# A change to a kernel

A Trainium2 kernel in raw Bass. Each change is traced through the code before it is run; then its result is given, and at the end why.

## The inputs

From the reference program:

~~~python
kernel_name = 'mk_xattn_seq_d1_seqx_r2_027cd3'
~~~

The reference program's inputs, by name, type and shape:

~~~text
x: float32 [8, 224, 512]
ctx_1024: float32 [8, 750, 512]
mask_BxS_bf0: bool [8, 224]
L0_xattn_sa_wqkv: float32 [512, 1536]
L0_xattn_sa_wproj: float32 [512, 512]
L0_xattn_sa_bproj: float32 [512]
L0_xattn_ed_wkv: float32 [512, 1024]
L0_xattn_ed_wq: float32 [512, 512]
L0_xattn_ed_wproj: float32 [512, 512]
L0_xattn_ed_bproj: float32 [512]
L0_xattn_ff_w1: float32 [512, 2048]
L0_xattn_ff_b1: float32 [2048]
L0_xattn_ff_w2: float32 [2048, 512]
L0_xattn_ff_b2: float32 [512]
L0_xattn_ln1_g: float32 [512]
L0_xattn_ln1_b: float32 [512]
L0_xattn_ln2_g: float32 [512]
L0_xattn_ln2_b: float32 [512]
L0_xattn_ln3_g: float32 [512]
L0_xattn_ln3_b: float32 [512]
~~~

## The kernel

This version passes the check below. Parts that the changes do not touch are left out, as marked.

~~~python
from contextlib import ExitStack
import concourse.bass as bass
from concourse import mybir
ALU = mybir.AluOpType
ACT = mybir.ActivationFunctionType
AX_X = mybir.AxisListType.X
F32 = mybir.dt.float32
F32R = mybir.dt.float32r
U8 = mybir.dt.uint8
P = 128
LN_EPS = 1e-5
CTX_TILES = 6
MASKED = -1e30
HI, LO = 0, 1
PASSES = ((HI, HI), (HI, LO), (LO, HI))
class WeightSplitter:
    def __init__(self, units, stage, landed, hi_done, lo_done):
        self.units, self.stage, self.landed = units, stage, landed
        self.hi_done, self.lo_done = hi_done, lo_done
    def load(self, sp, first=0, last=None):
        depth = len(self.stage)
        for n, (src, _, _) in list(enumerate(self.units))[first:last]:
            if n >= depth:
                sp.wait_ge(self.lo_done, n - depth + 1)
            sp.dma_start(self.stage[n % depth], src).then_inc(self.landed[n % depth], 16)
    def round_hi(self, act, n):
        depth = len(self.stage)
        _, dst, view = self.units[n]
        act.wait_ge(self.landed[n % depth], 16 * (n // depth + 1))
        act.copy(dst[:, HI], view(self.stage[n % depth])).then_inc(self.hi_done, 1)
    def keep_lo(self, eng, n):
        _, dst, view = self.units[n]
        eng.wait_ge(self.hi_done, n + 1)
        eng.tensor_tensor(dst[:, LO], view(self.stage[n % len(self.stage)]), dst[:, HI].bitcast(F32),
                          ALU.subtract).then_inc(self.lo_done, 1)
def stored(tile):
    return tile
def by_heads(tile):
    return tile.rearrange("p k (g j d) -> p (k g) j d", j=4, d=32)
def weight_halves(src, dst, interleave=None):
    src = src.rearrange("(k p) n -> p k n", p=P)
    if interleave is None:
        return [(src[:, 2 * h:2 * h + 2], dst[:, :, 2 * h:2 * h + 2], stored) for h in range(2)]
    return [(src[:, 2 * h:2 * h + 2],
             dst[:, :, 2 * h:2 * h + 2].rearrange("p s k (g d j) -> p s (k g) j d", g=4, d=interleave), by_heads)
            for h in range(2)]
class LayerNorm:
    def __init__(self, name, sem, sb, part, tiles, neg_half, offset):
        self.part, self.tiles, self.neg_half = part, tiles, neg_half
        self.rstd = sb(f"{name}_rstd", [part, tiles], F32, offset)
        self.var_eps = sb(f"{name}_var_eps", [part, tiles], F32, offset + 32)
        self.mean_var = sb(f"{name}_mean_var", [part, tiles, 2], F32, offset + 64)
        self.stats = sb(f"{name}_stats", [part, tiles + 1, 6], F32, offset + 64 + 32 * -(-tiles // 4))
        self.stats_done = sem(f"{name}_stats_done")
        self.aggr_done = sem(f"{name}_aggr_done")
        self.eps_done = sem(f"{name}_eps_done")
        self.rstd_done = sem(f"{name}_rstd_done")
        self.xhat_done = sem(f"{name}_xhat_done")
    def statistics(self, dve, t, src):
        dve.bn_stats(self.stats[:, t, :], src).then_inc(self.stats_done, 1)
    def variance(self, dve, r):
        n = self.tiles
        dve.wait_ge(self.stats_done, r * n + n)
        dve.memset(self.stats[:, n, :], 0.0)
        for t in range(n):
            dve.bn_aggr(self.mean_var[:, t, :], self.stats[:, t, :]).then_inc(self.aggr_done, 1)
        dve.wait_ge(self.aggr_done, r * n + n)
        dve.tensor_scalar(self.var_eps[:], self.mean_var[:, :, 1], LN_EPS, None, ALU.add).then_inc(self.eps_done, 1)
    def inverse_root(self, pool, r):
        pool.wait_ge(self.eps_done, r + 1)
        pool.tensor_tensor(self.rstd[:], self.var_eps[:], self.neg_half[0:self.part, 0:self.tiles],
                           ALU.pow).then_inc(self.rstd_done, 1)
    def normalise(self, eng, r, t, src, dst):
        if t == 0:
            eng.wait_ge(self.rstd_done, r + 1)
        eng.tensor_scalar(dst, src, self.mean_var[:, t, 0:1], self.rstd[:, t:t + 1],
                          ALU.subtract, ALU.mult).then_inc(self.xhat_done, 1)
class Banks:
    def __init__(self, plan, psum, read):
        self.psum, self.read = psum, read
        self.place, used, taken = {}, [0, 0], [-1, -1]
        keys = [self.key(item) for item in plan]
        ends = {key: n for n, key in enumerate(keys)}
        for key in keys:
            if key is not None and key not in self.place:
                bank = taken.index(min(taken))
                self.place[key] = bank, used[bank]
                used[bank] += 1
                taken[bank] = ends[key]
    @staticmethod
    def key(item):
        stage, name = item[:2]
        if stage == "sa":
            return item if name in ("Q", "K", "V", "P", "R", "Y") else None
        if name == "T":
            return item[:5]
        return item[:4] if name in ("K", "V", "E") else None
    def bank(self, key):
        return self.place[key][0]
    def wait_free(self, pe, key):
        bank, n = self.place[key]
        if n > 0:
            pe.wait_ge(self.read[bank], n)
    def wait_psum(self, eng, key):
        bank, n = self.place[key]
        eng.wait_ge(self.psum[bank], n + 1)
    def wait_read(self, eng, key):
        bank, n = self.place[key]
        eng.wait_ge(self.read[bank], n + 1)
def split_exactly(pool, one, hi, lo, src, hi_done, count):
    pool.tensor_tensor(hi, src, one[:].to_broadcast(list(src.shape)), ALU.mult).then_inc(hi_done, 1)
    pool.wait_ge(hi_done, count)
    return pool.tensor_tensor(lo, src, hi.bitcast(F32), ALU.subtract)
def product(pe, acc, lhs, rhs):
    steps = [(k, a, b) for k in range(4) for a, b in PASSES]
    for n, (k, a, b) in enumerate(steps):
        mm = pe.matmul(acc, lhs(a, k), rhs(b, k), start=n == 0, stop=n == len(steps) - 1)
    return mm
FIRST_ROUNDED = {0: (3,), 2: (4,), 3: (5,), 5: (6,), 7: (7, 8, 9), 9: (10,), 11: (11, 12, 13), 13: (14,), 15: (15,)}
NEXT_ROUNDED = {5: (0,), 7: (1,), 8: (2,), 9: (3,), 11: (4,), 13: (5,), 15: (6, 7)}
def feed_forward(nc, top, cn, at, ps, weights, ctx_tokens, x, ff_w1, ff_b1, ff_w2, ff_b2, ed_bproj, ln_params, next_weights,
                 x_cols, cols, ffn_out):
    B, T, C = x.shape
    FF = ff_w1.shape[1]
    KT, HT, CH = C // P, FF // P, FF // C
    TOK = 2 * P
    HALVES = B * T // TOK
    RING = HT // 2
    groups = [(0,)] + [(h, h + 1) for h in range(1, HALVES, 2)]
    LAST = len(groups) - 1
    tiles = [[2 * h + t for h in halves for t in range(2)] for halves in groups]
    TILES = 2 * HALVES
# ... lines 133 to 135 left out
    def sem(name):
        return top.enter_context(nc.semaphore("ff_" + name))
    def sb(name, shape, dt, offset):
        return at("ff_" + name, shape, dt, offset)
# ... lines 140 to 169 left out
    FFN = len(units)
# ... lines 171 to 174 left out
    def place(h):
        return slice(TOK * ((h + 1) % 2), TOK * ((h + 1) % 2) + TOK)
    def tokens(g):
        return place(0) if g == 0 else slice(0, 2 * TOK)
    def width(g):
        return TOK * len(groups[g])
    def rounded_behind(g, m):
        if g == LAST:
            return [FFN + u for u in NEXT_ROUNDED.get(m, ())]
        return FIRST_ROUNDED.get(m, ()) if g == 0 else ()
    def load_x(sp, h):
        if h > 0:
            sp.wait_ge(ln.xhat_done, 2 * h)
        sp.dma_start(xin[:], x_rows[h]).then_inc(x_landed, 16)
    def store_columns(sp, h):
        sp.wait_ge(cols_written, h + 1)
        sp.dma_start(col_halves[h], xcol).then_inc(cols_stored, 16)
    def store_result(sp, n):
        sp.wait_ge(y_done, n + 1)
        sp.dma_start(ffn_rows[n], y[:, n % 2]).then_inc(y_stored[n % 2], 16)
# ... lines 195 to 221 left out
    def last_store(sp):
        for n in tiles[LAST]:
            store_result(sp, n)
# ... lines 225 to 248 left out
        def prepare(h):
            for k in range(KT):
                act.wait_ge(xT_psum, KT * h + (k | 1) + 1)
                if k == 0 and h > 0:
                    act.wait_ge(cols_written, h + 1)
                act.activation(xT_f32[:, k, place(h)], ps_x[:, k], ACT.Identity, bias=cn["columns"][:, 5 * KT + k:5 * KT + k + 1],
                               scale=cn["columns"][:, 4 * KT + k:4 * KT + k + 1]).then_inc(xf_ready, 1)
# ... lines 256 to 275 left out
    def add_bias(dve, n, t):
        dve.wait_ge(y_psum, n + 1)
        if n >= 2:
            dve.wait_ge(y_stored[n % 2], 16 * (n // 2))
        dve.tensor_tensor(y[:, n % 2], ps_y[t], bias[:], ALU.add).then_inc(y_done, 1)
    def vector(dve):
        def normalise(h):
            dve.wait_ge(x_landed, 16 * h + 16)
            for t in range(2):
                ln.statistics(dve, t, xin[:, t])
            ln.variance(dve, h)
            if h > 0:
                dve.wait_ge(cols_stored, 16 * h)
            for t in range(2):
                ln.normalise(dve, h, t, xin[:, t], xhat[:, t])
        def copy_columns(h):
            dve.wait_ge(xT_psum, KT * h + KT)
            if h == 0:
                dve.wait_ge(xf_ready, KT)
            dve.tensor_copy(xcol, ps_x).then_inc(cols_written, 1)
        def split(h, tiles_of):
            for k in tiles_of:
                dve.wait_ge(xf_ready, KT * h + k + 1)
                dve.tensor_copy(xT[:, HI, k, place(h)], xT_f32[:, k, place(h)]).then_inc(xhi_done, 1)
                dve.wait_ge(xhi_done, KT * h + k + 1)
                dve.tensor_tensor(xT[:, LO, k, place(h)], xT_f32[:, k, place(h)], xT[:, HI, k, place(h)].bitcast(F32),
                                  ALU.subtract).then_inc(xlo_done, 1)
# ... lines 303 to 331 left out
    def last_add(dve):
        for t, n in enumerate(tiles[LAST]):
            add_bias(dve, n, t)
# ... lines 335 to 348 left out
        def transposes(h):
            if h > 0:
                pe.wait_ge(xf_ready, KT * h)
                pe.wait_ge(cols_written, h)
            for k in range(KT):
                for t in range(2):
                    if k == 0:
                        pe.wait_ge(ln.xhat_done, 2 * h + t + 1)
                    mm = pe.transpose(ps_x[:, k, P * t:P * (t + 1)], xhat[:, t, P * k:P * (k + 1)], cn["ident"][:])
                mm.then_inc(xT_psum, 1)
# ... lines 359 to 381 left out
            following = groups[g + 1] if g < LAST else ()
            every, middle = range(2 * len(halves)), 2
            hidden(g, 0)
            hidden(g, 1)
            result(pe, g, 0, every)
            hidden(g, 2)
            if following:
                transposes(following[0])
            result(pe, g, 1, every)
            hidden(g, 3)
            result(pe, g, 2, every[0:middle])
            if following:
                transposes(following[1])
            result(pe, g, 2, every[middle:])
            if following:
                result(pe, g, 3, every)
    def last_result(pe):
        result(pe, LAST, CH - 1, range(len(tiles[LAST])))
        pe.wait_ge(y_done, TILES - 2)
    return Stage(sync, gpsimd, scalar, vector, tensor, last={"tensor": last_result, "vector": last_add, "sync": last_store}, done={
        "weights": (ws.lo_done, len(units)), "hidden": (hlo_done, HT * len(groups)), "results": (y_done, TILES),
        "stored_0": (y_stored[0], 8 * TILES), "stored_1": (y_stored[1], 8 * TILES)})
def xattn_kernel(nc, x, ctx_in, mask, wqkv, wproj, bproj, ed_wkv, ed_wq, ed_wproj, ed_bproj,
                 ff_w1, ff_b1, ff_w2, ff_b2, ln1_g, ln1_b, ln2_g, ln2_b, ln3_g, ln3_b, out):
    B, T, C = x.shape
    FF = ff_w1.shape[1]
    KT = C // P
    ffn_out = nc.dram_tensor("ffn_out", (B * T, C), F32, kind="Internal").ap()
    res_out = nc.dram_tensor("res_out", (B, T, C), F32, kind="Internal").ap()
    q2_out = nc.dram_tensor("q2_out", (B, 2, KT, P, T), F32, kind="Internal").ap()
    col_rows = nc.dram_tensor("x_cols", (KT, P, B * T), F32, kind="Internal").ap()
    x_cols = col_rows.rearrange("k p (b t) -> b p k t", t=T)
    with ExitStack() as top:
        cn = {
            "ident": top.enter_context(nc.sbuf_tensor("ident", [P, P], F32)),
            "columns": top.enter_context(nc.sbuf_tensor("columns", [P, 6 * KT + FF // P], F32)),
            "one": top.enter_context(nc.sbuf_tensor("one", [P, 1], F32)),
            "neg_half": top.enter_context(nc.sbuf_tensor("neg_half", [P, 8], F32)),
            "ident_ready": top.enter_context(nc.semaphore("ident_ready")),
        }
        w_a, w_b = (top.enter_context(nc.sbuf_tensor(f"w_{n}", [P, 2, KT, C], F32R)) for n in "ab")
        ctx_tokens = top.enter_context(nc.sbuf_tensor("ctx_tokens", [P, CTX_TILES, C], F32))
        ctx_landed = top.enter_context(nc.semaphore("ctx_landed"))
        cols = {"tile": ctx_tokens[:, 0:2].rearrange("p a c -> p (a c)")[:, 0:KT * T].rearrange("p (k t) -> p k t", k=KT),
                "dram": col_rows, "landed": top.enter_context(nc.semaphore("cols_landed"))}
        base = nc.sbuf_base
        def at(name, shape, dt, offset):
            return nc.alloc_sbuf_tensor_at(name, shape, dt, offset=base + offset)
        w_c = at("w_c", [P, 2, KT, C], F32R, 22528)
        w_d = at("w_d", [P, 2, KT, C], F32R, 88064)
        ctx_ln = LayerNorm("ctx_ln", lambda n: top.enter_context(nc.semaphore(n)), at,
                           ctx_in.shape[1] // CTX_TILES, CTX_TILES, cn["neg_half"], 87616)
        sa_weights = {"q": w_a, "k": w_b, "v": w_c, "p": w_d}
        sources = {"q": wqkv[:, 0:C], "k": wqkv[:, C:2 * C], "v": wqkv[:, 2 * C:3 * C], "p": wproj}
        next_weights = [u for n in "qkvp" for u in weight_halves(sources[n], sa_weights[n], 32 if n in "qk" else None)]
        pair = top.enter_context(nc.psum_tensor("ps_pair", [P, 2, 512], F32))
        ps = [pair[:, 0], pair[:, 1], *(top.enter_context(nc.psum_tensor(f"ps_{i}", [P, 512], F32))[:] for i in range(2, 8))]
        ff = feed_forward(nc, top, cn, at, {"pair": pair[:], "all": ps}, [w_a, w_b, w_c, w_d], ctx_tokens, x, ff_w1, ff_b1, ff_w2,
                          ff_b2, ed_bproj, (ln1_g, ln1_b, ln2_g, ln2_b, ln3_g, ln3_b), next_weights, x_cols, cols, ffn_out)
        plan = plan_attention(B)
        banks = Banks(plan, *([top.enter_context(nc.semaphore(f"acc_{n}{i}")) for i in range(2)] for n in ("psum", "read")))
        sa = self_attention(nc, top, cn, at, ps, banks, [i[1:] for i in plan if i[0] == "sa"], sa_weights, ctx_tokens, ctx_landed,
                            ctx_ln, ctx_in, x, x_cols, cols, mask, bproj, ed_wq, ed_wkv, ff, ffn_out, res_out, q2_out)
        ca = cross_attention(nc, top, cn, at, ps, banks, [i[1:] for i in plan if i[0] == "ca"], w_a, w_b, ctx_tokens, ctx_landed,
                             ctx_ln, sa, ctx_in, ed_wproj, res_out, q2_out, out)
        with nc.Block() as block:
            @block.sync
            def _(sp):
                ff.sync(sp)
                for stage, *item in plan:
                    if stage != "ff":
                        (sa if stage == "sa" else ca).sync(sp, tuple(item))
                    else:
                        ff.last["sync"](sp)
                sp.wait_ge(*ca.done["stored"])
            @block.gpsimd
            def _(pool):
                ff.gpsimd(pool)
                for stage, *item in plan:
                    if stage != "ff":
                        (sa if stage == "sa" else ca).gpsimd(pool, tuple(item))
            @block.scalar
            def _(act):
                ff.scalar(act)
                for stage, *item in plan:
                    if stage != "ff":
                        (sa if stage == "sa" else ca).scalar(act, tuple(item))
            @block.vector
            def _(dve):
                ff.vector(dve)
                for stage, *item in plan:
                    if stage != "ff":
                        (sa if stage == "sa" else ca).vector(dve, tuple(item))
                    else:
                        ff.last["vector"](dve)
            @block.tensor
            def _(pe):
                ff.tensor(pe)
                for stage, *item in plan:
                    if stage != "ff":
                        (sa if stage == "sa" else ca).tensor(pe, tuple(item))
                    else:
                        ff.last["tensor"](pe)
NEXT_CONTEXT = [(-2, 6), (-1, 4), (-1, 5)]
NEXT_MEASURED = {1: (0,), 2: (1,), 7: (2,), 9: (3,), 10: (4, 5)}
NEXT_NORMALISED = {12: (0, 1), 13: (2,), 14: (3,), 15: (4, 5)}
BEFORE, BEHIND = 0, 1
def turned(m, a):
    return ("T", 0, m, a)
def turned_rest(m, a):
    return ("T_rest", 0, m, a)
def keys_of(G, a):
    return [("K", G, a, part) for part in range(2)]
def values_of(t):
    return [("V", 0, t, part) for part in range(2)]
def scores_of(first, last):
    return [("score", 0, u) for u in range(first, last)]
FIRST_IN_TURN = ("score", 0, 0)
EARLY = {
    (-10, BEHIND): [("pad",)],
    (-2, BEHIND): [turned(0, 0)],
    (-1, BEFORE): [turned_rest(0, 0)],
    (-1, BEHIND): [turned(1, 0)],
    (0, BEFORE): [turned_rest(1, 0)],
    (0, BEHIND): [turned(2, 0)],
    (1, BEFORE): [turned_rest(2, 0)],
    (1, BEHIND): [turned(3, 0)],
    (2, BEFORE): [turned_rest(3, 0), ("context", 1, 0)],
    (2, BEHIND): [turned(0, 1)],
    (3, BEFORE): [turned_rest(0, 1), turned(1, 1), ("K", 0, 0, 0)],
    (4, BEFORE): [turned_rest(1, 1), ("K", 0, 0, 1), turned(2, 1)],
    (4, BEHIND): [("K_rest", 0, 0), turned_rest(2, 1)],
    (5, BEHIND): [turned(3, 1), ("context", 1, 1)],
    (6, BEFORE): [turned_rest(3, 1), ("queries", 0), *values_of(0)],
    (7, BEFORE): keys_of(0, 1),
    (9, BEHIND): [("K_rest", 0, 1)],
    (11, BEHIND): values_of(1),
    (13, BEHIND): [("statistics", 1, 0), ("statistics", 1, 1)],
    (14, BEHIND): [("statistics", 1, 2), ("statistics", 1, 3)],
    (15, BEHIND): [*keys_of(1, 0), ("statistics", 1, 4), ("statistics", 1, 5), ("K_rest", 1, 0), *keys_of(1, 1), ("K_rest", 1, 1),
                   ("queries", 1), ("ones",), ("weights",)],
}
def plan_attention(B):
    other = plan_cross_attention(B)
    start = other.index(FIRST_IN_TURN)
    early = [item for slot in EARLY.values() for item in slot]
    assert set(early) >= set(other[:start])
    items = []
    for item in plan_self_attention(B):
        if item[0] == "other_stage":
            items += [("ca",) + o for o in EARLY.get(item[1:], ())]
        else:
            items.append(("sa",) + item)
    behind = items.index(("sa", "T_split", 0, 1)) + 1
    items[behind:behind] = [("ff", "last")]
    return items + [("ca",) + o for o in other[start:]]
class Stage:
    def __init__(self, sync, gpsimd, scalar, vector, tensor, last=None, done=None):
        self.sync, self.gpsimd, self.scalar, self.vector, self.tensor = sync, gpsimd, scalar, vector, tensor
        self.last = last
        self.done = done
    def wait(self, eng, *names):
        for name in names:
            what, n = self.done[name]
            if name in ("outputs", "queries", "values"):
                what.wait_psum(eng, n)
            else:
                eng.wait_ge(what, n)
LAG = 2
ROUNDED = "TRQKY"
FILLS = {0: [("Y", -2, 1)], 1: [("Y", -2, 2)], 2: [("V", 0, 0)], 3: [("V", 0, 1)], 4: [("Y", -2, 3)], 5: [("P", -1, 0)],
         6: [("Q", 1, 0)], 7: [("P", -1, 1)], 8: [("K", 1, 0)], 9: [("Q", 1, 1)], 10: [("K", 1, 1)], 11: [("Q", 1, 2)],
         12: [("K", 1, 2), ("R", -1, 0)], 13: [("Q", 1, 3), ("R", -1, 1)], 14: [("K", 1, 3)], 15: [("Y", -1, 0)]}
LAST_FILLS = {0: [("Y", -2, 1)], 1: [("Y", -2, 2)], 2: [("Y", -2, 3)], 4: [("P", -1, 0)], 5: [("P", -1, 1)],
              10: [("R", -1, 0), ("R", -1, 1)], 12: [("Y", -1, 0)], 13: [("Y", -1, 1)], 14: [("Y", -1, 2), ("Y", -1, 3)]}
Y_WEIGHTS = [3, 5]
FIRST_FILLS = {0: [("Q", 0, 2)], 1: [("K", 0, 2)], 2: [("Q", 0, 3)], 3: [("K", 0, 3)]}
def plan_self_attention(B):
    def after(name, b, m):
        read = [] if name == "P" else [(name + "_read", b, m)]
        rest = {"P": [("P_add", b, m)], "V": [], "R": [("R_split", b, m)]}.get(name, [("split", name, b, m)])
        if (name, m) == ("P", 1):
            rest += [("variance", b), ("finish", b)]
        if (name, m) == ("Y", 3):
            rest.append(("store_queries", b))
        return read, rest
    slots = 16 * B + 16
    NEXT_STATISTICS = {16 * (B - 1) + i: t for i, t in NEXT_MEASURED.items()}
    NEXT_NORMALISE = {16 * (B - 1) + i: t for i, t in NEXT_NORMALISED.items()}
    NEXT_WEIGHTS = [16 * (B - 1) + i for i in (-1, 0, 3, 4)]
    reads, rests = ({n: [] for n in range(slots + 4)} for _ in range(2))
    items = [("start",)]
    for m in range(2):
        items += [("T", 0, m), ("T_split", 0, m)]
    items.append(("load_columns", 1))
    for name, m in (("Q", 0), ("K", 0), ("Q", 1), ("K", 1), ("V", 0), ("V", 1)):
        read, rest = after(name, 0, m)
        items += [(name, 0, m)] + read + rest
        if (name, m) == ("K", 1):
            items.append(("masks", 0))
    for n in range(slots):
        b, i = n // 16, n % 16
        if b < B:
            items.append(("score", n))
        if 0 <= n - LAG < 16 * B:
            items.append(("prob", n - LAG))
        items += reads[n]
        if b < B:
            items.append(("exp", n))
        if (n - LAG) % 4 == 2 and 0 <= n - LAG < 16 * B:
            items.append(("recip", (n - LAG) // 4))
        items += rests[n]
        G = (n - LAG - 4) // 4
        if (n - LAG) % 4 == 0 and 0 <= G < 4 * B:
            items.append(("value", G))
            reads[n + 1].append(("sums_read", G))
            rests[n + 1].append(("scale", G))
            reads[n + 2].append(("scale_hi", G))
            rests[n + 2].append(("scale_lo", G))
        if b >= B - 1:
            items.append(("other_stage", n - 16 * B, BEFORE))
        if n < 4:
            fill = FIRST_FILLS[n]
        else:
            fill = [(name, b + d, m) for name, d, m in (FILLS[i] if b < B else LAST_FILLS.get(i, []))
                    if 0 <= b + d < B and not (name == "V" and b == 0)]
        for name, c, m in fill:
            items.append((name, c, m))
            read, rest = after(name, c, m)
            reads[n + 1] += read
            rests[n + 1] += rest
        if b + 1 < B:
            if i in (3, 4):
                items.append(("T", b + 1, i - 3))
                rests[n + 1].append(("T_split", b + 1, i - 3))
            if i == 6 and b + 2 < B:
                items.append(("load_columns", b + 2))
            if i == 14:
                items.append(("masks", b + 1))
        normalised = (10, 11) if b < B else (9, 9)
        items += [("normalise", b - 1, t) for t in range(2) if i == normalised[t] and 0 <= b - 1 < B]
        if i == 11 and 0 <= b - 1 < B:
            items.append(("store", b - 1))
        if n in Y_WEIGHTS:
            u = Y_WEIGHTS.index(n)
            items.append(("round_y", u))
            rests[n + 1].append(("keep_y", u))
        if n == Y_WEIGHTS[-1] + 2:
            items.append(("stage_next",))
        if b < B and i in (12, 15):
            items.append(("load_residual" if i == 12 else "add_bias", b))
        if b < B and i == 15:
            items.append(("load_ffn", b))
        if n in NEXT_WEIGHTS:
            u = NEXT_WEIGHTS.index(n)
            items.append(("round_next", u))
            rests[n + 1].append(("keep_next", u))
        if (b - B, i) in NEXT_CONTEXT:
            items.append(("next_context", NEXT_CONTEXT.index((b - B, i))))
        items += [("next_statistics", t) for t in NEXT_STATISTICS.get(n, ())]
        items += [("next_normalise", t) for t in NEXT_NORMALISE.get(n, ())]
        if b >= B - 1:
            items.append(("other_stage", n - 16 * B, BEHIND))
    return items
def self_attention(nc, top, cn, at, ps, banks, plan, w, ctx_tokens, ctx_landed, ctx_ln, ctx_in, x, x_cols, cols, mask, bproj,
                   ed_wq, ed_wkv, ff, ffn_out, res_out, q2_out):
    B, T, C = x.shape
    KT = C // P
    H, HD, GH = 16, 32, 4
    TQ = T // 2
    SCALE = float(C) ** -0.5
    STACK = {"Q": (HI, LO, HI), "K": (HI, HI, LO)}
    KS = 3 * HD
    STACKED = 16 * 3
    TILES = 3
    def sem(name):
        return top.enter_context(nc.semaphore("sa_" + name))
    def sb(name, shape, dt, offset):
        return at("sa_" + name, shape, dt, offset)
    res = sb("res", [TQ, 2, C], F32, 153600)
    wy = sb("w_y", [P, 2, KT, C], F32R, 104448)
    fin = sb("fin", [TQ, 2, C], F32, 132096)
    bias = sb("bias", [TQ, C], F32, 136192)
    rhat = sb("rhat", [TQ, 2, C], F32, 128000)
    xT = sb("xT", [P, 2, KT, T], F32R, 6144)
    rT = sb("rT", [P, 2, KT, T], F32R, 120832)
    f32 = sb("f32", [P, TILES, C], F32, 0)
    rows = sb("rows", [P, 2, 2, 2, T], F32R, 13312)
    stack = {n: sb(f"{n}_stack", [KS, H, T], F32R, offset) for n, offset in (("Q", 38912), ("K", 53248))}
    v = sb("v", [TQ, 2, C], F32, 138240)
    prob = sb("prob", [TQ, 4, TQ + T], F32, 67584)
    probT = sb("probT", [P, 8, T + TQ], F32, 72960)
    maxes = sb("maxes", [TQ, 4, 2], F32, 87296)
    sums = sb("sums", [TQ, 2, 2, GH], F32, 87328)
    inv = sb("inv", [TQ, 2, GH], F32, 87392)
    rinv = sb("rinv", [TQ, 2, 2, P], F32, 149504)
    rinv_T = sb("rinv_T", [P, 2, T], F32, 151552)
    of = sb("of", [P, 2, T], F32, 157696)
    oT = sb("oT", [P, 2, KT, T], F32R, 142336)
    yT = sb("yT", [P, 2, KT, T], F32R, 159488)
    mask_u8 = sb("mask_u8", [TQ, T], U8, 22272)
    causal = sb("causal", [TQ, 2, T], F32, 20480)
    masks = sb("masks", [TQ, 2, 2, T], F32, 83712)
    tin = cols["tile"]
    ctx = ctx_tokens[0:ctx_in.shape[1] // CTX_TILES]
    ps_s, ps_t, ps_o, ps_acc = ps[0:2], ps[2:4], ps[4:6], ps[6:8]
    ln2 = LayerNorm("ln2", sem, sb, TQ, 2, cn["neg_half"], 87424)
    mask_landed, res_landed, fin_landed, bias_landed = (
        sem(n) for n in ("mask_landed", "res_landed", "fin_landed", "bias_landed"))
    stacked = {n: [sem(f"{n}_stacked{m}") for m in range(KT)] for n in "QK"}
    causal_ready, mask_ready, mask_half, masks_ready, bias_added = (
# ... lines 693 to 715 left out
    def bank(item):
        return banks.bank(("sa",) + item)
    def wait_psum(eng, item):
        banks.wait_psum(eng, ("sa",) + item)
    def wait_read(eng, item):
        banks.wait_read(eng, ("sa",) + item)
    def wait_tile_read(eng, item):
        i, n = tile[item]
        eng.wait_ge(tile_read[i], n + 1)
    def wait_tile_free(eng, item):
        i, n = tile[item]
        if n > 0:
            eng.wait_ge(tile_read[i], n)
    def f_tile(item):
        t = f32[:, tile[item][0]]
        return t[:, 0:2 * T].rearrange("p (k t) -> p k t", k=2) if item[0] in "TR" else t[:, 0:T]
    def rounded(item, half):
        name, b, m = item
        if name in ("T", "R"):
            return (xT if name == "T" else rT)[:, half, 2 * m:2 * m + 2, :]
        return yT[:, half, m, :] if name == "Y" else rows[:, "QK".index(name), half, m % 2, :]
    ffn_tokens = ffn_out.rearrange("(b t) c -> b t c", b=B)
    def tokens(a, b):
        return a[b].rearrange("(t p) c -> p t c", p=TQ)
    def load_mask(sp, b):
        sp.dma_start(mask_u8[:], mask[b].partition_broadcast(TQ)).then_inc(mask_landed, 16)
    def load_residual(sp, b):
        sp.dma_start(res[:], tokens(x, b)).then_inc(res_landed, 16)
    def load_ffn(sp, b):
        sp.dma_start(fin[:], tokens(ffn_tokens, b)).then_inc(fin_landed, 16)
# ... lines 746 to 803 left out
    def gpsimd(pool, item):
# ... lines 805 to 812 left out
        if name == "split":
            _, n, b, m = item
            wait_read(pool, item[1:])
            G = KT * b + m
# ... lines 817 to 850 left out
    def scalar(act, item):
# ... lines 852 to 861 left out
        if name == "sums_read":
            G = item[1]
            act.wait_ge(o_psum, G + 1)
            act.copy(rinv_T[:, G % 2], ps_o[G % 2][:, T:2 * T]).then_inc(rinvT_done, 1)
        if name == "scale_hi":
            G = item[1]
# ... lines 868 to 877 left out
        if name == "T":
# ... lines 879 to 885 left out
            ins.then_inc(t_read, 1)
        if name not in ("Q_read", "K_read", "V_read", "R_read", "Y_read"):
            return
        name, item = name[0], (name[0],) + item[1:]
# ... lines 890 to 910 left out
    def vector(dve, item):
        name = item[0]
        if name == "masks":
            b = item[1]
            dve.wait_ge(mask_landed, 16 * (b + 1))
            if b >= 2:
                dve.wait_ge(max_done, 16 * (b - 1))
            dve.tensor_scalar(masks[:, b % 2, 0], mask_u8[:], MASKED, None, ALU.mult).then_inc(mask_ready, 1)
        if name == "score":
            n = item[1]
            dve.wait_ge(s_psum, n + 1)
            if n % H == 0:
                dve.wait_ge(masks_ready, n // H + 1)
            for q in range(2):
                ins = dve.tensor_tensor_reduce(
                    prob[:, n % 4, TQ * q:TQ + T * q], ps_s[n % 2][0:TQ, T * q:T * q + TQ * (q + 1)],
                    masks[:, (n // H) % 2, q, 0:TQ * (q + 1)], -1.0, 3e38, ALU.add, ALU.min,
                    maxes[:, n % 4, q:q + 1])
            ins.then_inc(max_done, 1)
        if name == "prob":
            n = item[1]
            dve.wait_ge(t_psum, n + 1)
            dve.tensor_copy(probT[0:TQ, n % 8], ps_t[n % 2][0:TQ, 0:T + TQ]).then_inc(probT_done, 1)
        if name == "recip":
            G = item[1]
            dve.wait_ge(exp_done, GH * (G + 1))
            dve.reciprocal(inv[:], sums[:, G % 2]).then_inc(inv_done, 1)
            dve.wait_ge(inv_done, G + 1)
            dve.tensor_copy(rinv[:, G % 2].rearrange("p q (j d) -> p q j d", d=HD),
                            inv[:].unsqueeze(3).to_broadcast([TQ, 2, GH, HD])).then_inc(recip_done, 1)
        if name == "scale":
            G = item[1]
            dve.wait_ge(rinvT_done, G + 1)
            if G >= 2:
                dve.wait_ge(olo_done, G - 1)
            dve.tensor_tensor(of[:, G % 2], ps_o[G % 2][:, 0:T], rinv_T[:, G % 2], ALU.mult)\
                .then_inc(of_done, 1)
        if name == "scale_lo":
            G = item[1]
            dve.wait_ge(ohi_done, G + 1)
            dve.tensor_tensor(oT[:, LO, G % KT], of[:, G % 2], oT[:, HI, G % KT].bitcast(F32),
                              ALU.subtract).then_inc(olo_done, 1)
        if name in ("T_split", "R_split"):
            what = (name[0],) + item[1:]
            if what[0] == "T":
                dve.wait_ge(t_read, 2 * what[1] + what[2] + 1)
                if what[1] > 0 and what[2] == 0:
                    wait_psum(dve, last_of_x[what[1] - 1])
            else:
                wait_read(dve, what)
                if what[1] > 0 and what[2] == 0:
                    wait_psum(dve, ("Y", what[1] - 1, KT - 1))
            dve.tensor_copy(rounded(what, HI), f_tile(what)).then_inc(thi_done, 1)
            dve.wait_ge(thi_done, thi_count[what])
            dve.tensor_tensor(rounded(what, LO), f_tile(what), rounded(what, HI).bitcast(F32),
                              ALU.subtract).then_inc(tile_read[tile[what][0]], 1)
        if name == "keep_y":
            ws.keep_lo(dve, item[1])
        if name == "P_add":
            _, b, t = item
            what = ("P", b, t)
            if t == 0:
                dve.wait_ge(bias_added, 2 * (b + 1))
            wait_psum(dve, what)
            dve.tensor_tensor(res[:, t], ps_acc[bank(what)][0:TQ, :], res[:, t], ALU.add)\
                .then_inc(banks.read[bank(what)], 1)
            wait_read(dve, what)
            ln2.statistics(dve, t, res[:, t])
        if name == "variance":
            ln2.variance(dve, item[1])
        if name == "normalise":
            _, b, t = item
            if b > 0 and t == 0:
                wait_psum(dve, ("R", b - 1, 1))
            ln2.normalise(dve, b, t, res[:, t], rhat[:, t])
        if name == "next_statistics":
            t = item[1]
            if t % 2 == 0:
                dve.wait_ge(first_landed[t // 2], 16)
            ctx_ln.statistics(dve, t, ctx[:, t])
            if t == CTX_TILES - 1:
                ctx_ln.variance(dve, 0)
    ident = cn["ident"][0:TQ, 0:TQ]
    def tensor(pe, item):
        name = item[0]
        if name == "score":
            n = item[1]
            b, h = n // H, n % H
            if h % GH == 0:
                for q in "QK":
                    pe.wait_ge(stacked[q][h // GH], STACKED * (b + 1))
            if n >= 2:
                pe.wait_ge(max_done, n - 1)
            for q in range(2):
                mm = pe.matmul(ps_s[n % 2][0:TQ, T * q:T * q + TQ * (q + 1)],
                               stack["Q"][:, h, TQ * q:TQ * (q + 1)], stack["K"][:, h, 0:TQ * (q + 1)],
                               start=True, stop=True)
            mm.then_inc(s_psum, 1)
        if name == "prob":
            n = item[1]
            pe.wait_ge(exp_done, n + 1)
            if n >= 2:
                pe.wait_ge(probT_done, n - 1)
            for i in range(3):
                mm = pe.transpose(ps_t[n % 2][0:TQ, TQ * i:TQ * (i + 1)],
                                  prob[:, n % 4, TQ * i:TQ * (i + 1)], ident)
            mm.then_inc(t_psum, 1)
        if name == "value":
            G = item[1]
            b, g, o = G // KT, G % KT, ps_o[G % 2]
            if G >= 2:
                pe.wait_ge(of_done, G - 1)
            else:
                ff.wait(pe, "results")
            pe.wait_ge(recip_done, G + 1)
            for q in range(2):
                pe.transpose(o[:, T + TQ * q:T + TQ * (q + 1)], rinv[:, G % 2, q, :], ident)
            if g == 0:
                for t in range(2):
                    wait_read(pe, ("V", b, t))
            pe.wait_ge(probT_done, GH * (G + 1))
            for kt, out_cols, cols_of in ((0, slice(0, T), slice(0, T)), (1, slice(TQ, T), slice(T, T + TQ))):
                for j in range(GH):
                    h = GH * g + j
                    mm = pe.matmul(o[HD * j:HD * (j + 1), out_cols], v[:, kt, HD * h:HD * (h + 1)],
                                   probT[0:TQ, h % 8, cols_of], start=kt == 0, stop=kt == 1)
            mm.then_inc(o_psum, 1)
        if name not in ("Q", "K", "V", "P", "R", "Y"):
            return
        _, b, m = item
        a = ps_acc[bank(item)]
        banks.wait_free(pe, ("sa",) + item)
        if name == "R":
            if m == 0:
                pe.wait_ge(ln2.xhat_done, 2 * (b + 1))
            for k in range(2):
                for t in range(2):
                    mm = pe.transpose(a[:, T * k + TQ * t:T * k + TQ * (t + 1)],
                                      rhat[:, t, P * (2 * m + k):P * (2 * m + k + 1)], ident)
        elif name in ("Q", "K", "Y"):
            src, wt = (rT, wy) if name == "Y" else (xT, w[name.lower()])
            if m == 0 and name != "K":
                for half in range(2):
                    wait_tile_read(pe, ("R" if name == "Y" else "T", b, half))
            mm = product(pe, a[:, 0:T], lambda c, k: wt[:, c, k, P * m:P * (m + 1)],
                         lambda c, k: src[:, c, k, :])
        else:
            src, wt = (xT, w["v"]) if name == "V" else (oT, w["p"])
            if name == "P" and m == 0:
                pe.wait_ge(olo_done, KT * (b + 1))
            mm = product(pe, a[0:TQ, :], lambda c, k: src[:, c, k, TQ * m:TQ * (m + 1)],
                         lambda c, k: wt[:, c, k, :])
        mm.then_inc(banks.psum[bank(item)], 1)
    return Stage(sync, gpsimd, scalar, vector, tensor, done={
                     "outputs": (banks, ("sa", "P", B - 1, 1)), "queries": (banks, ("sa", "Y", B - 1, KT - 1)),
                     "values": (banks, ("sa", "V", B - 1, 1)), "masked": (masks_ready, B),
                     "query_stacks": (stacked["Q"][KT - 1], STACKED * B), "key_stacks": (stacked["K"][KT - 1], STACKED * B), "maxima": (max_done, H * B), "probabilities": (probT_done, H * B),
                     "scaled": (of_done, KT * B), "value_products": (o_psum, KT * B), "results": (fin_done, B),
                     "results_stored": (res_stored, 16), "queries_stored": (y_stored, 32)})
SLOTS = 12
NORMALISE = (1, 3, 5, 7, 9, 10)
LAST_D = 4
LAST_E = {0: ((5, 2, 1, 0), (6, 2, 1, 1), (8, 2, 1, 2), (9, 2, 1, 3)),
          1: ((5, 1, 0, 0), (6, 1, 1, 0)),
          2: ((5, 1, 0, 1), (6, 1, 1, 1), (8, 1, 0, 2), (9, 1, 1, 2)),
          3: ((7, 1, 0, 3), (7, 1, 1, 3))}
VECTOR_SUMS = {3: (2,), 2: (1, 2), 1: (1,)}
STATISTICS = ((0, 5), (0, 7), (0, 9), (0, 11), (1, 0), (1, 1))
def plan_cross_attention(B):
    NG = 4 * B
    items, late = [], []
    for s in range(-1, NG + 4):
        g, b = s % 4, s // 4
        fill = {i: [] for i in range(SLOTS)}
        def put(slots, item, there):
            for part, i in enumerate(slots):
                if there:
                    fill[i].append(item + (part,))
        keys, now = 0 <= s < NG, 0 <= b < B
        if g == 0:
            put((0, 0, 1, 1), ("E", b - 2, 0), 0 <= b - 2 < B - 1)
            put((2, 3), ("K", s, 0), keys)
            put((4, 5), ("K", s, 1), keys)
            put((7, 9), ("V", b, 0), now)
        elif g == 1:
            put((0, 1), ("K", s, 0), keys)
            put((2, 3), ("K", s, 1), keys)
            put((4, 5), ("V", b, 1), now and b > 0)
            put((6, 6, 7, 7), ("E", b - 2, 1), 0 <= b - 2 < B - 2)
            put((8, 9), ("V", b, 2), now)
        elif g == 2:
            put((0, 1), ("K", s, 0), keys)
            put((2, 3), ("K", s, 1), keys)
            put((5, 6), ("V", b, 3), now)
            put((8, 9), ("V", b, 4), now)
        else:
            put((0, 1), ("K", s, 0), keys)
            put((2, 3), ("K", s, 1), keys)
            put((4, 5), ("V", b, 5), now)
            for n in range(8):
                if b + 1 < B:
                    fill[4 + n].append(("T", b + 1, n % 4, n // 4))
        for i, c, m, part in LAST_E.get(s - NG, ()):
            fill[i].append(("E", B - c, m, part))
        for i in range(SLOTS):
            scores = []
            if 0 <= s - 1 < NG and 4 <= i:
                scores = [("score", s - 1, 2 * (i - 4) + a) for a in range(2)]
            if 0 <= s - 3 < NG:
                items.append(("prob", s - 3, i))
            if i == 2 and 0 <= s - 2 < NG:
                items.append(("M", s - 2))
            items += scores[:1]
            items += fill[i]
            items += late
            late = [("T_rest",) + item[1:4] for item in fill[i] if item[0] == "T"]
            items += [(item[0] + "_rest",) + item[1:3] for item in fill[i] if item[0] + str(item[3]) in ("K1", "E3")]
            if i == 3 and 0 <= s - 4 < NG:
                items.append(("value", s - 4, 2))
            if i == (3 if s <= NG else LAST_D) and 0 <= s - 4 < NG:
                items.append(("D", s - 4))
            items += scores[1:]
            if i == SLOTS - 1 and 0 <= s - 1 < NG:
                items.append(("negate", s - 1))
            if i % 4 == 3 and 0 <= s - 3 < NG and (s - 3, i) != (NG - 1, SLOTS - 1):
                items.append(("sum", s - 3, i))
            if i == 3 and keys:
                items.append(("queries", s))
            if i in (7, 10) and 0 <= s - 3 < NG:
                items.append(("value", s - 3, (i - 7) // 3))
            if now and b + 1 < B:
                if b > 0 and (g, i) in STATISTICS:
                    items.append(("statistics", b + 1, STATISTICS.index((g, i))))
                if g == 1 and i == 9:
                    items.append(("offset", b + 1))
                if g == 2 and i in NORMALISE:
                    items.append(("normalise", b + 1, NORMALISE.index(i)))
        if g == 3 and b + 2 < B:
            items += [("context", b + 2, a) for a in range(2)]
        if g == 1 and 0 <= b - 2 < B - 1:
            items.append(("store", b - 2))
        if g == 2 and 0 <= b - 1 < B:
            items.append(("result", b - 1))
    return items
def score_numbers(plan):
    users = [item for item in plan if item[0] in ("score", "M")]
    return {item: n for n, item in enumerate(users)}
def cross_attention(nc, top, cn, at, ps, banks, plan, wk, wv, ctx_tile, ctx_landed, ln, sa, ctx_in, ed_wproj, res_out, q2_out,
                    out):
    B, T, C = out.shape
    J = ctx_in.shape[1]
    KT = C // P
    HD, GH = 32, 4
    H = C // HD
    TQ = T // 2
    NT = CTX_TILES
    JT = J // NT
    JH = J // 2
    JP = JH + 1
    STACK_Q, STACK_K = (HI, LO, HI), (HI, HI, LO)
    KS = 3 * HD
    KM = KS + 2
    STACKED_K, STACKED_Q, STACKED_M = 16 * 3, 16 * 3, 16 * 2
    UNITS, SCORES, PAIRS, SUMS, XT = 12, 16, 3, 5, 8
    def sem(name):
        return top.enter_context(nc.semaphore("ca_" + name))
    def sb(name, shape, dt, offset):
        return at("ca_" + name, shape, dt, offset)
    wp_tiles = [sb("wp_0", [P, 3, C], F32, 116736), sb("wp_3", [P, 1, C], F32, 36224)]
    wp = [wp_tiles[k // 3][:, k % 3, :] for k in range(KT)]
    xs = ctx_tile[0:JT]
    xT = sb("xT", [P, 2, KT, 2, JP], F32R, 6144)
    xT_f32 = sb("xT_f32", [P, KT, 2, JP], F32, 6144 + 4 * KT * 2 * JP)
    keys = sb("keys", [P, 2, 2, JP], F32R, 30208)
    k_stack = sb("k_stack", [KM, H, 2, JP], F32R, 38912)
    q_stack = sb("q_stack", [KM, H, T], F32R, 138240)
    v = [sb(f"v_{i}", [JT, NT, C], F32, offset) for i, offset in enumerate((88064, 104448))]
    probT = [sb(f"probT_{i}", [P, GH, 2, T], F32, offset) for i, offset in enumerate((152576, 159744, 122880))]
    partial = sb("partial", [JT, GH, T], F32, 130048)
    ones = sb("ones", [JT, HD], F32, 5888)
    maxes = sb("maxes", [TQ, 2, GH, 2], F32, 6016)
    negmax = sb("negmax", [TQ, 2, GH], F32, 6080)
    mrow = sb("mrow", [GH, 2, T], F32R, 4096)
    oT = [sb(f"oT_{i}", [P, KT, T], F32, offset) for i, offset in enumerate((100352, 133632))]
    res = sb("res", [TQ, 2, C], F32, 0)
    ps_p, ps_s, ps_o, ps_acc = ps[0:2], ps[2:5], ps[5], ps[6:8]
    shift = sb("shift", [JT, NT], F32, 6112)
    res_landed, wp_landed, out_stored = sem("res_landed"), sem("wp_landed"), sem("out_stored")
    k_stacked = [sem(f"k_stacked{g}") for g in range(KT)]
    q_stacked = [sem(f"q_stacked{g}") for g in range(KT)]
    m_stacked, constants_ready = sem("m_stacked"), sem("constants_ready")
    s_psum, s_read, neg_done, d_psum = sem("s_psum"), sem("s_read"), sem("neg_done"), sem("d_psum")
    p_psum, exp_done, value_done = sem("p_psum"), sem("exp_done"), sem("value_done")
    partial_done, o_read, inv_done = sem("partial_done"), sem("o_read"), sem("inv_done")
    khi_done, mhi_done, xhi_done, xlo_done, shift_done = (
        sem(n) for n in ("khi_done", "mhi_done", "xhi_done", "xlo_done", "shift_done"))
    s_place = score_numbers(plan)
    ident = cn["ident"]
    def acc_of(*product):
        return ps_acc[banks.bank(("ca",) + product)]
    def acc_psum(*product):
        return banks.psum[banks.bank(("ca",) + product)]
    def acc_read(*product):
        return banks.read[banks.bank(("ca",) + product)]
    def wait_acc_psum(eng, *product):
        banks.wait_psum(eng, ("ca",) + product)
    def wait_acc_read(eng, *product):
        banks.wait_read(eng, ("ca",) + product)
    def tokens(a, b):
        return a[b].rearrange("(t p) c -> p t c", p=TQ)
    def sums_of(G, pair):
        return SUMS * G + 2 * pair + 1
    def by_vector(G, u):
        return u // GH in VECTOR_SUMS.get(KT * B - G, ())
    def sync(sp, item):
        name = item[0]
        if name == "weights":
            sa.wait(sp, "queries")
            wp_rows = ed_wproj.rearrange("(k p) n -> p k n", p=P)
            sp.dma_start(wp_tiles[0][:], wp_rows[:, 0:3]).then_inc(wp_landed, 16)
            sp.dma_start(wp_tiles[1][:], wp_rows[:, 3:KT]).then_inc(wp_landed, 16)
        if name == "queries":
            G = item[1]
            b, g = G // KT, G % KT
            if G == 0:
                sa.wait(sp, "outputs", "scaled")
            if g == 0:
                what, n = sa.done["queries_stored"]
                sp.wait_ge(what, n * (b + 1))
            if b > 0:
                sp.wait_ge(p_psum, UNITS * (G - KT + 1))
            for c, half in enumerate(STACK_Q):
                sp.dma_start(q_stack[HD * c:HD * (c + 1), GH * g:GH * (g + 1), :].bitcast(F32),
                             q2_out[b, half, g].rearrange("(j d) t -> d j t", d=HD)).then_inc(q_stacked[g], 16)
        if name == "K_rest" and item[2] == 1:
            G = item[1]
            g = G % KT
            for a in range(2):
                wait_acc_read(sp, "K", G, a)
            if G == 0:
                sa.wait(sp, "value_products", "maxima")
            if G >= KT:
                sp.wait_ge(p_psum, UNITS * (G - KT + 1))
            for c, half in enumerate(STACK_K):
                sp.dma_start(k_stack[HD * c:HD * (c + 1), GH * g:GH * (g + 1)].bitcast(F32),
                             keys[:, half].bitcast(F32)).then_inc(k_stacked[g], 16)
        if name == "M":
            G = item[1]
            g = G % KT
            sp.wait_ge(s_read, s_place[item] + 1)
            for half in (HI, LO):
                sp.dma_start(q_stack[KS + half:KS + half + 1, GH * g:GH * (g + 1), :].bitcast(F32),
                             mrow[:, half].bitcast(F32)).then_inc(m_stacked, 16)
        if name == "context":
            _, b, a = item
            wait_acc_psum(sp, "T", b - 1, KT - 1, a)
            half = slice(NT // 2 * a, NT // 2 * (a + 1))
            sp.dma_start(xs[:, half], ctx_in[b].rearrange("(p t) c -> p t c", t=NT)[:, half]).then_inc(ctx_landed, 16)
        if name == "result":
            b = item[1]
            if b > 0:
                sp.wait_ge(out_stored, 16 * b)
            what, n = sa.done["results_stored"]
# ... lines 1274 to 1287 left out
    def gpsimd(pool, item):
# ... lines 1289 to 1293 left out
        if name == "ones":
# ... lines 1295 to 1300 left out
            pool.wait_ge(constants_ready, 3)
        if name == "sum" and not by_vector(*item[1:]):
            _, G, u = item
            pair, total = u // GH, partial[:]
# ... lines 1305 to 1319 left out
    def scalar(act, item):
# ... lines 1321 to 1340 left out
        if name == "M":
# ... lines 1342 to 1348 left out
            act.copy(mrow[:, HI], ps_s[n % 3][0:GH, 0:T]).then_inc(mhi_done, 1)
        if name not in ("K", "V", "T"):
            return
        if name in ("K", "V") and item[-1] == 0:
# ... lines 1353 to 1374 left out
    def vector(dve, item):
        name = item[0]
        if name == "score":
            _, G, u = item
            n = s_place[item]
# ... lines 1380 to 1392 left out
        if name == "negate":
            G = item[1]
            dve.wait_ge(s_read, s_place["score", G, SCORES - 1] + 1)
            dve.tensor_reduce(negmax[:], maxes[:], AX_X, ALU.max, negate=True)\
                .then_inc(neg_done, 1)
# ... lines 1398 to 1413 left out
        if name == "D":
            G = item[1]
# ... lines 1416 to 1444 left out
    def half_product(pe, part, acc, lhs, rhs):
        for k in (2 * part, 2 * part + 1):
            for i, (a, b) in enumerate(PASSES):
                mm = pe.matmul(acc, lhs(a, k), rhs(b, k), start=(k, i) == (0, 0), stop=(k, i) == (3, 2))
        return mm
    def tensor(pe, item):
        name = item[0]
        if name == "prob":
# ... lines 1453 to 1466 left out
            mm.then_inc(p_psum, 1)
        if name == "score":
            _, G, u = item
            n, j, q, a = s_place[item], u // 4, (u // 2) % 2, u % 2
# ... lines 1471 to 1503 left out
        if name == "D":
            G = item[1]
# ... lines 1506 to 1511 left out
            mm.then_inc(d_psum, 1)
        if name not in ("K", "V", "T", "E"):
            return
        product = item if name == "T" else item[:3]
        acc = acc_of(*product)
        if name == "T" or item[-1] == 0:
            banks.wait_free(pe, ("ca",) + product)
        if name == "K":
            _, G, a, part = item
# ... lines 1521 to 1551 left out
_PRE = "L0_xattn_"
_INS = ["x", "ctx_1024", "mask_BxS_bf0"] + [_PRE + n for n in (
    "sa_wqkv", "sa_wproj", "sa_bproj", "ed_wkv", "ed_wq", "ed_wproj", "ed_bproj", "ff_w1", "ff_b1", "ff_w2", "ff_b2",
    "ln1_g", "ln1_b", "ln2_g", "ln2_b", "ln3_g", "ln3_b")]
def kernel(**inputs):
# ... lines 1557 to 1562 left out
    for name in _INS:
        a = _np.ascontiguousarray(inputs[name])
        arrays[f"in_{name}_dram"] = a
        args.append(nc.dram_tensor(f"in_{name}_dram", a.shape, _mybir.dt.from_np(a.dtype), kind="ExternalInput").ap())
    out = nc.dram_tensor("out_0_dram", inputs["x"].shape, _mybir.dt.float32, kind="ExternalOutput").ap()
# ... lines 1568 to 1571 left out
~~~

## The check

Each version is built for the chip and then run in the instruction-level simulator with its race detector on. The run must end, and the outputs must be finite and agree with the reference within bounds. A version can fail by a data race, a semaphore race, a deadlock, NaN or inf, wrong values, a read of memory that it has not written, or a refusal by the build. The simulator fills memory that was never written with NaN and refuses most reads of bytes that still belong to an earlier tile. The race detector takes semaphore waits and drains, with what follows from them, as order. Queue order serves between TensorE's matmuls and transposes, except in the row-tile case below; on another engine it does not order a compute instruction's write after an earlier compute instruction's read, whatever the distance. It also counts as data races, when nothing orders them, two engines on one PSUM bank and 32-partition quadrant, reads included; two matmuls from different row tiles of one tiling mode into one bank and quadrant; and two Pool instructions in which different Q7 cores both read or both write the same 16 partitions, the cores being counted from each operand's start partition. A wait on an engine's compute instruction covers its earlier compute instructions. Most reads of SBUF or PSUM bytes last written under another tensor's name are refused, padding included.

## Change 1, to the kernel above

~~~diff
--- before.py
+++ after.py
@@ -1068,6 +1068,7 @@
                      "scaled": (of_done, KT * B), "value_products": (o_psum, KT * B), "results": (fin_done, B),
                      "results_stored": (res_stored, 16), "queries_stored": (y_stored, 32)})
 SLOTS = 12
+SCORED = (0, 1, 2, 2, 2, 3, 4, 6, 8, 10, 12, 14, 16)
 NORMALISE = (1, 3, 5, 7, 9, 10)
 LAST_D = 4
 LAST_E = {0: ((5, 2, 1, 0), (6, 2, 1, 1), (8, 2, 1, 2), (9, 2, 1, 3)),
@@ -1114,8 +1115,8 @@
             fill[i].append(("E", B - c, m, part))
         for i in range(SLOTS):
             scores = []
-            if 0 <= s - 1 < NG and 4 <= i:
-                scores = [("score", s - 1, 2 * (i - 4) + a) for a in range(2)]
+            if 0 <= s - 1 < NG:
+                scores = [("score", s - 1, u) for u in range(SCORED[i], SCORED[i + 1])]
             if 0 <= s - 3 < NG:
                 items.append(("prob", s - 3, i))
             if i == 2 and 0 <= s - 2 < NG:
~~~

### Trace

1. Hunk 1 adds `SCORED`, 13 integers indexed 0 to 12. Hunk 2 drops the guard `4 <= i` and takes scores `range(SCORED[i], SCORED[i + 1])` for group s-1. It moves list positions of `score` items, and so touches `s_place`, the `ps_s` ring of three, `maxes`, and any index found from a score's place, `FIRST_IN_TURN` included.

2. Which scores go where? Slot 0 gives u=0, slot 1 u=1, slots 2 and 3 none (2..2), slot 4 u=2, slot 5 u=3, slot 6 u=4,5, slot 7 u=6,7, slot 11 u=14,15. That is sixteen in all, none lost, and `SCORED[12]` exists for i=11. The same index never arises twice, so `score_numbers` stays a bijection.

3. Are the operands of the earlier scores issued by then? For G=s-1, `("queries", s)` sits at slot 3 of the preceding step, and `K_rest` for part a=1 at slot 5 (g=0) or slot 3. Both precede slot 0 of step s in plan order, so no circular wait comes from this.

4. What of the order against M? Formerly step s held M(s-2) at slot 2 and score(s-1,0) at slot 4, so `score(G,0)` followed `M(G-1)` on the tensor queue. Now scores u=0 and u=1 come before it. `maxes` is a single buffer, read by `negate` of G-1 through `dve.tensor_reduce(negmax[:], maxes[:], ...)`. The vector score lines that might hold a wait on `neg_done` are left out, so this remains open and is not used for the verdict.

5. Where else does a score's position count? `start = other.index(FIRST_IN_TURN)` with `FIRST_IN_TURN = ("score", 0, 0)`. Then `return items + [("ca",) + o for o in other[start:]]`, while every item in `EARLY` is inserted beforehand. Formerly score(0,0) was first in slot 4 of s=1, so `other[:start]` held all of slots 0 to 3 of that step. Now it is in slot 0, and `items += scores[:1]` puts it before `items += fill[i]`.

6. Which items now follow the start? At s=1, g=1: `put((0, 1), ("K", s, 0), keys)` and `put((2, 3), ("K", s, 1), keys)`. So K(1,0,0), K(1,0,1), K(1,1,0), K(1,1,1), `K_rest` for (1,0) and (1,1), and `("queries", 1)` at slot 3 are all in `other[start:]`.

7. Are they still in `EARLY`? Yes: `(15, BEHIND)` lists `*keys_of(1, 0)`, `("K_rest", 1, 0)`, `*keys_of(1, 1)`, `("K_rest", 1, 1)`, `("queries", 1)`. The builder's check `assert set(early) >= set(other[:start])` asks for a superset only; a shorter prefix still passes. The build does not stop there, and those seven items are executed twice.

8. What does the second `("queries", 1)` do on the sync queue? G=1 gives b=0, g=1. `if G == 0` is false, `if g == 0` is false, `if b > 0` is false, so no wait is issued. Three DMAs write `q_stack[HD * c:HD * (c + 1), 4:8, :]` in each run. Sync waits between the runs concern K reads, through `wait_acc_read(sp, "K", G, a)`, and not `q_stacked[1]`. The Trainium skill's DMA page says two DMAs through one engine are not ordered; the completion semaphore is the order. Two writes to the same SBUF bytes are therefore unordered.

9. And the second K(1,0)? `Banks` places a key once, with place (bank, n). The second part 0 calls `banks.wait_free(pe, ...)`, which waits only for `read[bank] >= n`, the reads of earlier owners. The first run's own read would be count n+1. Between the runs the printed order gives only K(1,1) in the other bank and score(0,0), so no printed wait holds the tensor engine back. The matmul can rewrite the bank while the first copy is still read: the same bank and quadrants, two engines. The reader's `wait_psum` (n+1) is likewise already met for the second run.

10. Could the surplus counts hang instead? They only raise semaphores (`k_stacked[1]`, `q_stacked[1]` reach 96 where 48 is waited for), so waits pass early. The wait for 48 on `q_stacked[1]` may now be met by a mixture of six DMAs, a semaphore race, but it is consumed only by score(1,0) in step 2, later than the faults of steps 8 and 9.

11. Ranking: the duplicated K products and query DMAs come first, unordered by the printed lines on every schedule. The mixed semaphore counts come after, and the `maxes` order of step 4 is only possible. Values might even agree, since the repeats write the same data, so the forecast is a data race over `q_stack` or the accumulator bank.

Verdict before the run: it fails with a data race (chance of passing: 4 in 100).

### Result

The version failed with a data race.

~~~text
PsumBankConflict: PSUM bank conflict (core 0): Activation READ(ps_6) and the earlier PE WRITE(ps_6) both use PSUM bank 6, partitions 0-31, and nothing orders them: the earlier instruction is PE instruction #4158 and engine Activation is only synchronized with PE instructions through #4141.
Prior Instruction I-13742 :  PE Matmult out=[dt.float32@ps_6_set:[[512, 128], [1, 376]]] in=[dt.float32r@ca_xT_104_set+752:[[6016, 128], [1, 376]], dt.float32r@w_a_set+640:[[4096, 128], [1, 128]]] start_tensor_calc=False stop_tensor_calc=False tile_size=(128, 128) tile_position=(0, 0) 
Current Instruction I-3670 : ACT TensorCopy wait:S[ca_k_stacked0]>=48 out=[dt.float32r@ca_keys_106_set:[[1504, 128], [1, 376]]] in=[dt.float32@ps_6_set:[[512, 128], [1, 376]]]  update:S[ca_khi_done]++1
~~~

## Trying a fix

Steps 6, 7 and 9 found this fault. PE matmul I-13742 reads `ca_xT` and `w_a+640` into `ps_6`: a repeated K(1,1) product. ACT's `keys` copy in the message still reads that bank. Each item needs one run; filtering the tail leaves `EARLY` and `SCORED` intact.

~~~diff
--- before.py
+++ after.py
@@ -535,5 +535,5 @@
     behind = items.index(("sa", "T_split", 0, 1)) + 1
     items[behind:behind] = [("ff", "last")]
-    return items + [("ca",) + o for o in other[start:]]
+    return items + [("ca",) + o for o in other[start:] if o not in early]
 class Stage:
     def __init__(self, sync, gpsimd, scalar, vector, tensor, last=None, done=None):
~~~

The filter drops exactly the seven repeated items, which have already run from `EARLY`, so each bank place and each stacked count is used once again. The early scores stay. The risk left is step 4: scores 0 and 1 now precede M of the group before, and `maxes` may have been protected only through M's wait for `neg_done`. Whether the left-out vector lines wait themselves is unknown, which keeps the chance near even. Chance of passing: 56 in 100.

The patched version passed the check.

The run confirms that, with each item run once, the earlier scores pass; it was not run on a chip. The filter cures the fault at the cut and gives up no part of the change. The cause's "a repeated K(1,1) product" is false: column offset 128 gives group 1, but `xT+752` is k=1, half 0, so it is K(1,0). Deleting the seven entries from `EARLY` instead is untested.

## Why change 1 failed

The deciding rule comes from the message and the Trainium skill's PSUM page: two engines on one bank and quadrant need order. `wait_free` counts only the reads of earlier owners, so it cannot order a repeat. Before the change, K(1,0) entered only from `EARLY`, its place in `other` lying before the cut. A chip could be harmed: the page reports `PSUM_COLLISION` and wrong reads where such accesses overlap; not run there.

The trace in hindsight. The forecast was right. Steps 5 to 7 found the moved cut and the repeats; step 9 decided it. Step 8 is false in "Sync waits between the runs concern K reads": `weights`, after the first `("queries", 1)`, also issues `sa.wait(sp, "queries")`. That does not order the `q_stack` writes, but no run shows that second fault, and the patched version lacks it because the repeated queries are filtered out. Step 4's doubt over `maxes` rested on left-out lines; the patched version keeps that order, so in the simulator it is closed. Step 10's 48 for `q_stacked[1]` also rested on a left-out wait. Step 3 misnames an item: with G=s-1, the preceding step's item is `("queries", s - 1)`, not `("queries", s)`; its conclusion stands.

To carry over. When a change reorders a generated plan, check every index or cut taken from an item's position, and whether items hoisted by hand now also fall behind the cut and run twice.
